# On-chip transposes replace the DRAM round trip for the last chunk's interaction rows, with a reordered step plan and an earlier dense split

A Trainium2 kernel in raw Bass, reviewed for correctness before it was run.

## The reference

~~~python
import numpy as np
import jax
import jax.numpy as jnp
def _softmax(x, axis=-1):
    return jax.nn.softmax(x, axis=axis)
def _gelu(x):
    return jax.nn.gelu(x, approximate=True)
def _silu(x):
    return jax.nn.silu(x)
def _sigmoid(x):
    return jax.nn.sigmoid(x)
def _layernorm(x, axis=-1, eps=1e-05):
    m = jnp.mean(x, axis=axis, keepdims=True)
    v = jnp.var(x, axis=axis, keepdims=True)
    return (x - m) / jnp.sqrt(v + eps)
def _scatter_add(tgt, idx, src, axis=0):
    return tgt.at[idx].add(src)
def _segment_sum(src, seg, n):
    return jax.ops.segment_sum(src, seg, n)
kernel_name = 'mk_dlrm_tower_d1_rec_r8_4ed4d6'
def setup_inputs(seed: int=0):
    np.random.seed(seed)
    _w = jnp.asarray
    def _rec_inputs():
        import jax
        import jax.numpy as jnp
        _tk = jax.random.key(seed)
        ids = jnp.stack([jax.random.randint(jax.random.fold_in(_tk, 200 + f), (2048,), 0, v, jnp.int32) for f, v in enumerate([12500, 1000, 1250, 1000, 1000, 1000, 1000, 12500, 12500, 125000, 1000, 1250, 1000, 12500, 1000, 1250, 1000, 1000, 12500, 12500, 1000, 12500, 12500, 1000, 1250, 1000])], axis=1)
        tbl_0 = 0.05 * jax.random.normal(jax.random.fold_in(_tk, 500 + 0), (12500, 128), jnp.float32)
        tbl_1 = 0.05 * jax.random.normal(jax.random.fold_in(_tk, 500 + 1), (1000, 128), jnp.float32)
        tbl_2 = 0.05 * jax.random.normal(jax.random.fold_in(_tk, 500 + 2), (1250, 128), jnp.float32)
        tbl_3 = 0.05 * jax.random.normal(jax.random.fold_in(_tk, 500 + 3), (1000, 128), jnp.float32)
        tbl_4 = 0.05 * jax.random.normal(jax.random.fold_in(_tk, 500 + 4), (1000, 128), jnp.float32)
        tbl_5 = 0.05 * jax.random.normal(jax.random.fold_in(_tk, 500 + 5), (1000, 128), jnp.float32)
        tbl_6 = 0.05 * jax.random.normal(jax.random.fold_in(_tk, 500 + 6), (1000, 128), jnp.float32)
        tbl_7 = 0.05 * jax.random.normal(jax.random.fold_in(_tk, 500 + 7), (12500, 128), jnp.float32)
        tbl_8 = 0.05 * jax.random.normal(jax.random.fold_in(_tk, 500 + 8), (12500, 128), jnp.float32)
        tbl_9 = 0.05 * jax.random.normal(jax.random.fold_in(_tk, 500 + 9), (125000, 128), jnp.float32)
        tbl_10 = 0.05 * jax.random.normal(jax.random.fold_in(_tk, 500 + 10), (1000, 128), jnp.float32)
        tbl_11 = 0.05 * jax.random.normal(jax.random.fold_in(_tk, 500 + 11), (1250, 128), jnp.float32)
        tbl_12 = 0.05 * jax.random.normal(jax.random.fold_in(_tk, 500 + 12), (1000, 128), jnp.float32)
        tbl_13 = 0.05 * jax.random.normal(jax.random.fold_in(_tk, 500 + 13), (12500, 128), jnp.float32)
        tbl_14 = 0.05 * jax.random.normal(jax.random.fold_in(_tk, 500 + 14), (1000, 128), jnp.float32)
        tbl_15 = 0.05 * jax.random.normal(jax.random.fold_in(_tk, 500 + 15), (1250, 128), jnp.float32)
        tbl_16 = 0.05 * jax.random.normal(jax.random.fold_in(_tk, 500 + 16), (1000, 128), jnp.float32)
        tbl_17 = 0.05 * jax.random.normal(jax.random.fold_in(_tk, 500 + 17), (1000, 128), jnp.float32)
        tbl_18 = 0.05 * jax.random.normal(jax.random.fold_in(_tk, 500 + 18), (12500, 128), jnp.float32)
        tbl_19 = 0.05 * jax.random.normal(jax.random.fold_in(_tk, 500 + 19), (12500, 128), jnp.float32)
        tbl_20 = 0.05 * jax.random.normal(jax.random.fold_in(_tk, 500 + 20), (1000, 128), jnp.float32)
        tbl_21 = 0.05 * jax.random.normal(jax.random.fold_in(_tk, 500 + 21), (12500, 128), jnp.float32)
        tbl_22 = 0.05 * jax.random.normal(jax.random.fold_in(_tk, 500 + 22), (12500, 128), jnp.float32)
        tbl_23 = 0.05 * jax.random.normal(jax.random.fold_in(_tk, 500 + 23), (1000, 128), jnp.float32)
        tbl_24 = 0.05 * jax.random.normal(jax.random.fold_in(_tk, 500 + 24), (1250, 128), jnp.float32)
        tbl_25 = 0.05 * jax.random.normal(jax.random.fold_in(_tk, 500 + 25), (1000, 128), jnp.float32)
        _rk = jax.random.fold_in(_tk, 7)
        r_dense_features = -0.000520686 + 1.00062 * jax.random.normal(jax.random.fold_in(_rk, 101), (2048, 128), jnp.float32)
        W_top1 = 0.0405887 * jax.random.normal(jax.random.fold_in(_tk, 801), (607, 512), jnp.float32)
        W_top2 = 0.0441942 * jax.random.normal(jax.random.fold_in(_tk, 802), (512, 256), jnp.float32)
        W_top3 = 0.0625 * jax.random.normal(jax.random.fold_in(_tk, 803), (256, 1), jnp.float32)
        b_top1 = jnp.zeros((512,), jnp.float32)
        b_top2 = jnp.zeros((256,), jnp.float32)
        return (r_dense_features, ids, tbl_0, tbl_1, tbl_2, tbl_3, tbl_4, tbl_5, tbl_6, tbl_7, tbl_8, tbl_9, tbl_10, tbl_11, tbl_12, tbl_13, tbl_14, tbl_15, tbl_16, tbl_17, tbl_18, tbl_19, tbl_20, tbl_21, tbl_22, tbl_23, tbl_24, tbl_25, W_top1, b_top1, W_top2, b_top2, W_top3)
    r_dense_features, ids, tbl_0, tbl_1, tbl_2, tbl_3, tbl_4, tbl_5, tbl_6, tbl_7, tbl_8, tbl_9, tbl_10, tbl_11, tbl_12, tbl_13, tbl_14, tbl_15, tbl_16, tbl_17, tbl_18, tbl_19, tbl_20, tbl_21, tbl_22, tbl_23, tbl_24, tbl_25, W_top1, b_top1, W_top2, b_top2, W_top3 = _rec_inputs()
    def _L0_rec_setup():
        import jax, jax.numpy as jnp
        import numpy as np
        B, F, D = (2048, 26, 128)
        key = jax.random.key(seed)
        k1, k2 = jax.random.split(key)
        dense_features = jax.random.normal(k1, (B, D), dtype=jnp.float32)
        sparse_values = jax.random.normal(k2, (B, F, D), dtype=jnp.float32)
        return {'dense_features': dense_features, 'sparse_values': sparse_values}
    _L0_rec_all = _L0_rec_setup()
    _L0_rec_in = {k: v for k, v in _L0_rec_all.items() if k in ()}
    del _L0_rec_all
    return {'r_dense_features': r_dense_features, 'ids': ids, 'tbl_0': tbl_0, 'tbl_1': tbl_1, 'tbl_2': tbl_2, 'tbl_3': tbl_3, 'tbl_4': tbl_4, 'tbl_5': tbl_5, 'tbl_6': tbl_6, 'tbl_7': tbl_7, 'tbl_8': tbl_8, 'tbl_9': tbl_9, 'tbl_10': tbl_10, 'tbl_11': tbl_11, 'tbl_12': tbl_12, 'tbl_13': tbl_13, 'tbl_14': tbl_14, 'tbl_15': tbl_15, 'tbl_16': tbl_16, 'tbl_17': tbl_17, 'tbl_18': tbl_18, 'tbl_19': tbl_19, 'tbl_20': tbl_20, 'tbl_21': tbl_21, 'tbl_22': tbl_22, 'tbl_23': tbl_23, 'tbl_24': tbl_24, 'tbl_25': tbl_25, 'W_top1': W_top1, 'b_top1': b_top1, 'W_top2': W_top2, 'b_top2': b_top2, 'W_top3': W_top3}
def reference(r_dense_features, ids, tbl_0, tbl_1, tbl_2, tbl_3, tbl_4, tbl_5, tbl_6, tbl_7, tbl_8, tbl_9, tbl_10, tbl_11, tbl_12, tbl_13, tbl_14, tbl_15, tbl_16, tbl_17, tbl_18, tbl_19, tbl_20, tbl_21, tbl_22, tbl_23, tbl_24, tbl_25, W_top1, b_top1, W_top2, b_top2, W_top3):
    import jax
    import jax.numpy as jnp
    def _L0_rec_ref(dense_features, sparse_values):
        import jax, jax.numpy as jnp
        import numpy as np
        B, F, D = (2048, 26, 128)
        sd = jnp.einsum('bfd,bd->bf', sparse_values, dense_features)
        ss = jnp.einsum('bfd,bgd->bfg', sparse_values, sparse_values)
        iu, ju = jnp.triu_indices(F, k=1)
        pairs = ss[:, iu, ju]
        return jnp.concatenate([dense_features, sd, pairs], axis=1)
    e = jnp.stack([tbl_0[ids[:, 0]], tbl_1[ids[:, 1]], tbl_2[ids[:, 2]], tbl_3[ids[:, 3]], tbl_4[ids[:, 4]], tbl_5[ids[:, 5]], tbl_6[ids[:, 6]], tbl_7[ids[:, 7]], tbl_8[ids[:, 8]], tbl_9[ids[:, 9]], tbl_10[ids[:, 10]], tbl_11[ids[:, 11]], tbl_12[ids[:, 12]], tbl_13[ids[:, 13]], tbl_14[ids[:, 14]], tbl_15[ids[:, 15]], tbl_16[ids[:, 16]], tbl_17[ids[:, 17]], tbl_18[ids[:, 18]], tbl_19[ids[:, 19]], tbl_20[ids[:, 20]], tbl_21[ids[:, 21]], tbl_22[ids[:, 22]], tbl_23[ids[:, 23]], tbl_24[ids[:, 24]], tbl_25[ids[:, 25]]], axis=1)
    z = _L0_rec_ref(r_dense_features, e)
    z = z.reshape(z.shape[0], -1)
    h = jnp.concatenate([z, r_dense_features], axis=1)
    h = jnp.maximum(h @ W_top1 + b_top1, 0.0)
    h = jnp.maximum(h @ W_top2 + b_top2, 0.0)
    y = h @ W_top3
    return y
_drawn_inputs = setup_inputs
def setup_inputs(seed=0):
    import zlib
    import numpy as np
    out = dict(_drawn_inputs(seed))
    spreads = {'b_top1': (0.0, 0.1), 'b_top2': (0.0, 0.1)}
    factors = {}
    for name, (base, spread) in spreads.items():
        noise = np.random.default_rng([zlib.crc32(name.encode()), seed]).standard_normal(out[name].shape)
        drawn = base * np.exp(spread * noise) if base else spread * noise
        out[name] = jnp.asarray(drawn.astype(out[name].dtype))
    for name, factor in factors.items():
        out[name] = (out[name] * factor).astype(out[name].dtype)
    return out
~~~

## The kernel before

This version passed the check below.

~~~python
from contextlib import ExitStack
from itertools import accumulate
import concourse.bass as bass
from concourse import mybir
B, F, D = 2048, 26, 128
H1, H2 = 512, 256
NPAIR = F * (F - 1) // 2
ONE_HOT = (1, 3, 4, 5, 6, 10, 12, 14, 16, 17)
ROWS = 1000
GATHERED = tuple(f for f in range(F) if f not in ONE_HOT)
NO, NG = len(ONE_HOT), len(GATHERED)
COLUMNS = GATHERED + ONE_HOT
CH = 256
NCH = B // CH
TILES = CH // 128
GROUPS = CH // 4
FW = F + 1
KT = 8
KP = ROWS // KT
SPLIT = KP // 16 * 16
TILE_W = 128 * FW
ET_TILES = 3
PHASE = (
    "O5 Z0 Z1 G4 G5 G6 G7 X0 Z2 W0 O6 T0 K0 D0 D1 O7 K1 D2 D3 T1 O8 D4 D5 K2 D6 D7 D8 T2 O9 T3 M0 G0 G1 "
    "G2 G3 O0 T4 O1 Y0 T5 O2 O3 T6 O4 T7").split()
LAST = (
    "O5 Z0 Z1 G4 G5 G6 G7 X0 Z2 W0 O6 T0 K0 D0 D1 O7 K1 D2 D3 T1 O8 D4 D5 K2 D6 D7 D8 T2 O9 T3 M0 G0 G1 "
    "G2 G3 T4 Y0 T5 T6 T7").split()
TAIL = (
    "Z0 Z1 Z2 G4 G5 G6 G7 W0 X0 D0 D1 D2 D3 D4 D5 D6 D7 D8 K0 K1 K2 M0 Y0").split()
END = (
    "X0 Z0 K0 Z1 K1 Z2 K2 M0 Y0").split()
AHEAD = 5
LAST_WRITES, LAST_READS = ("SSAA", "SASASASAS")
G_STEPS = 8
def later(kind, n):
    if kind == "O" and n < AHEAD:
        return 1
    if kind in "ZXKMY":
        return -2
    return -1 if kind in "WDZXKMYy" or kind == "G" and n >= G_STEPS // 2 else 0
PLAN = [(step[0].upper(), p + later(step[0], int(step[1:])), int(step[1:])) for p in range(-1, NCH + 2)
        for step in (PHASE if p < NCH - 1 else LAST if p < NCH else TAIL if p == NCH else END)
        if 0 <= p + later(step[0], int(step[1:])) < NCH]
SIZES = (4, 4, 4, 4)
FIELD_AT = list(accumulate(SIZES, initial=0))
TR_TABLES = max(SIZES)
TR_HALF = len(SIZES)
TR_SLOTS = TILES * TR_HALF
PAIRS = (NO + 1) // 2
G_BANKS = 4
G_GROUPS = GROUPS // G_BANKS
ID_RING = 2
OH_RING = 12
ROW_RING = 6
STAGES = 5
def ends_pair(n):
    return n % 2 == 1 or n == NO - 1
STARTED = [x for x in PLAN if x[0] == "T" or x[0] == "O" and x[2] % 2 == 0]
SLOT = {x: i for i, x in enumerate(STARTED)}
EMPTIED = {(kind, c, n - n % 2 if kind == "O" else n): i for i, (kind, c, n) in enumerate(
    x for x in PLAN if x[0] == "T" or x[0] == "O" and ends_pair(x[2]))}
BLOCKS = ((6, 4, 0, 0), (14, 4, 0, 80), (10, 4, 1, 0), (0, 2, 1, 64), (22, 2, 1, 116), (24, 2, 1, 124),
          (2, 2, 2, 0), (4, 2, 2, 48), (18, 4, 2, 92))
KZ = 3
ZW = KZ * 128
W_READY = 1 + 2 * (KZ + 2)
BIAS_ROW = ZW - 1
QUARTERS = 4
ET_BANKS = 4
LANDED = [16 * sum(block[2] == part for block in BLOCKS) for part in range(KZ)]
def z_inputs():
    rows = [-1] * ZW
    for i0, n, part, at in BLOCKS:
        for j in range(i0 + 1, FW):
            for i in range(i0, i0 + n):
                r = part * 128 + at + (j - i0 - 1) * n + i - i0
                if j == F:
                    rows[r] = D + COLUMNS[i]
                elif j > i:
                    a, b = sorted((COLUMNS[i], COLUMNS[j]))
                    rows[r] = D + F + a * (F - 1) - a * (a - 1) // 2 + b - a - 1
    return rows
def rows_use(c, n):
    i = c * TR_SLOTS + n
    landed = sum(16 * SIZES[j % TR_HALF] for j in range(i % ROW_RING, i + 1, ROW_RING))
    return i % ROW_RING, landed
def wait(eng, sem, value):
    if value > 0:
        eng.wait_ge(sem, value)
def dlrm_tower(nc, dense_t, ids_gather, ids_one_hot, tables, w1_dense, w1_z, w2, b2, w3, out):
    f32, f32r, i32 = mybir.dt.float32, mybir.dt.float32r, mybir.dt.int32
    ALU, ACT = mybir.AluOpType, mybir.ActivationFunctionType
    ctx = ExitStack()
    with ctx:
        def sb(name, shape, dt=f32):
            return ctx.enter_context(nc.sbuf_tensor(name, shape, dt))
        def banks(name, n):
            return [ctx.enter_context(nc.psum_tensor(f"{name}{i}", [128, 512], f32)) for i in range(n)]
        def sem(name):
            return ctx.enter_context(nc.semaphore(name))
        ident = sb("ident", [128, 128])
        first_row = sb("first_row", [128, 1])
        table_hi = sb("table_hi", [128, NO, KT, D], f32r)
        table_lo = sb("table_lo", [128, NO, KT, D], f32r)
        idx = sb("idx", [128, NCH * TILES * NG], i32)
        rows = sb("rows", [128, ROW_RING, TR_TABLES, D])
        idb = sb("idb", [128, ID_RING, 2, CH], i32)
        one_hot = sb("one_hot", [128, OH_RING, CH], f32r)
        xt = [sb(f"xt{i}", [128, CH]) for i in range(2)]
        et = sb("et", [128, ET_TILES * TILE_W])
        gram = sb("gram", [128, GROUPS * F])
        zt_raw = sb("zt_raw", [128, KZ, CH])
        x_parts = [sb(f"x_{part}", [128, CH], f32r) for part in ("hi", "lo")]
        zt_parts = [sb(f"zt_{part}", [128, KZ, CH], f32r) for part in ("hi", "lo")]
        h1_parts = [sb(f"h1_{part}", [128, H1 // 128, CH], f32r) for part in ("hi", "lo")]
        h2 = sb("h2", [128, H2 // 128, CH])
        y = h2[0:1, 0, :]
        spare = et[:, (ET_TILES - 1) * TILE_W:]
        raw = sb("raw", [128, 1024])
        W = KT * D
        staging = [spare[:, i * W:(i + 1) * W] for i in range(3)] + [raw[:, 0:W], gram[:, 0:W]]
        table = [staging[n % STAGES].rearrange("p (k d) -> p k d", k=KT) for n in range(NO)]
        flat_h2, flat_z = [t[:, :, :].rearrange("p a b -> p (a b)") for t in (h2, zt_raw)]
        w1_raw = [flat_h2, flat_z[:, 0:H1], raw[:, 0:H1], spare[:, W:W + H1]]
        w1_again = raw[:, H1:2 * H1]
        w2_raw = spare[:, 0:W]
        w1_parts = [sb(f"w1_{part}", [128, 1 + KZ, H1], f32r) for part in ("hi", "lo")]
        w2_parts = [sb(f"w2_{part}", [128, H1 // 128, H2], f32r) for part in ("hi", "lo")]
        w3s = sb("w3s", [128, H2 // 128])
        b2s = sb("b2s", [128, H2 // 128])
        gram_rows = nc.dram_tensor("gram_rows", (F, F, QUARTERS, GROUPS), f32).ap()
        et_ps = banks("et_ps", ET_BANKS)
        g_ps = banks("g_ps", 2)
        m_ps = banks("m_ps", 2)
        idx_in = [sem(f"idx_in{i}") for i in range(2)]
        idb_in = [sem(f"idb_in{i}") for i in range(ID_RING)]
        table_in = [sem(f"table_in{n}") for n in range(NO)]
        xt_in = [sem(f"xt_in{i}") for i in range(2)]
        w_in = [sem(f"w_in{i}") for i in range(KZ + 3)]
        consts = sem("consts")
        table_hi_done = sem("table_hi_done")
        table_lo_done = sem("table_lo_done")
        w_ready = sem("w_ready")
        one_set = sem("one_set")
        z_in = [sem(f"z_in{n}") for n in range(KZ)]
        written = sem("written")
        g_cleared = sem("g_cleared")
        rows_in = [sem(f"rows_in{j}") for j in range(ROW_RING)]
        oh_ready = sem("oh_ready")
        oh_used = sem("oh_used")
        t_done = sem("t_done")
        et_copied = sem("et_copied")
        xt_copied = sem("xt_copied")
        g_done = sem("g_done")
        g_copied = sem("g_copied")
        zt_hi_done = sem("zt_hi_done")
        zt_split = sem("zt_split")
        x_hi_done = sem("x_hi_done")
        x_split = sem("x_split")
        h1_sums = sem("h1_sums")
        h1_hi_done = sem("h1_hi_done")
        h1_split = sem("h1_split")
        h2_sums = sem("h2_sums")
        h2_done = sem("h2_done")
        y_sums = sem("y_sums")
        y_copied = sem("y_copied")
        y_out = sem("y_out")
        waits_apart = sem("waits_apart")
        block = ctx.enter_context(nc.Block())
        def apart(eng):
            eng.sem_inc(waits_apart, 1)
        def et_tile(tile):
            return et[:, tile % ET_TILES * TILE_W:(tile % ET_TILES + 1) * TILE_W]
        def et_fields(tile, f, n):
            return et_tile(tile).rearrange("d (b f) -> d f b", f=FW)[:, f:f + n, :]
        def write_gram(eng, c, name):
            writes = [q for q in range(QUARTERS) if name == (LAST_WRITES[q] if c == NCH - 1 else "S")]
            if writes:
                eng.wait_ge(g_copied, (c + 1) * G_BANKS)
                for part in range(KZ):
                    wait(eng, z_in[part], c * LANDED[part])
            for q in writes:
                src = gram[32 * q + 1:32 * q + FW, :].rearrange("j (i g) -> j i g", i=F)
                eng.dma_start(gram_rows[:, :, q, :], src).then_inc(written, 16)
        def read_block(eng, c, n, name):
            i0, width, part, at = BLOCKS[n]
            if name == (LAST_READS[n] if c == NCH - 1 else "S"):
                eng.wait_ge(written, (c + 1) * 16 * QUARTERS)
                wait(eng, zt_split, c * KZ)
                if part == KZ - 1:
                    eng.wait_ge(one_set, 1)
                src = gram_rows[i0:F, i0:i0 + width].rearrange("j i q g -> j i (q g)")
                eng.dma_start(zt_raw[at:at + width * (F - i0), part, :], src).then_inc(z_in[part], 16)
        @block.sync
        def _(sp):
            def load_ids(pair):
                c, i = divmod(pair, PAIRS)
                before, half = divmod(pair - ID_RING, PAIRS)
                wait(sp, oh_ready, (before * NO + min(2 * half + 2, NO)) * KT)
                n = min(2, NO - 2 * i)
                src = ids_one_hot[c:c + 1, 2 * i:2 * i + n, :]
                sp.dma_start(idb[:, pair % ID_RING, 0:n, :], src.broadcast_to([128, n, CH]))\
                    .then_inc(idb_in[pair % ID_RING], 16)
            def load_dense(c):
                wait(sp, xt_copied, c - 1)
                wait(sp, x_split, c - 1)
                sp.dma_start(xt[c % 2][:, :], dense_t[:, c * CH:(c + 1) * CH]).then_inc(xt_in[c % 2], 16)
            first = TILES * NG
            sp.dma_start(idx[:, 0:first], ids_gather[:, 0:first]).then_inc(idx_in[0], 16)
            load_ids(0)
            for n, f in enumerate(ONE_HOT):
                if n >= STAGES:
                    sp.wait_ge(table_lo_done, n - STAGES + 1)
                src = tables[f].rearrange("(p k) d -> p k d", k=KT)
                sp.dma_start(table[n][0:SPLIT], src[0:SPLIT]).then_inc(table_in[n], 16)
                sp.dma_start(table[n][SPLIT:KP], src[SPLIT:KP]).then_inc(table_in[n], 16)
                if n == 1:
                    load_ids(1)
                if n == 4:
                    load_dense(0)
                if n in (5, 7, NO - 1):
                    load_ids({5: 2, 7: 3}.get(n, PAIRS - 1))
            loaded = PAIRS
            sp.dma_start(idx[:, first:], ids_gather[:, first:]).then_inc(idx_in[1], 16)
            load_dense(1)
            sp.wait_ge(table_lo_done, 9)
            sp.dma_start(w1_raw[0], w1_dense[0:D, :]).then_inc(w_in[0], 16)
            sp.dma_start(w1_again, w1_dense[D:, :]).then_inc(w_in[0], 16)
            for k in range(KZ):
                sp.dma_start(w1_raw[1 + k], w1_z[k * 128:(k + 1) * 128, :]).then_inc(w_in[1 + k], 16)
            sp.dma_start(w2_raw.rearrange("p (k n) -> p k n", n=H2), w2.rearrange("(k p) n -> p k n", p=128))\
                .then_inc(w_in[KZ + 1], 16)
            sp.dma_start(b2s[:, :], b2).then_inc(w_in[KZ + 2], 16)
            sp.dma_start(w3s[:, :], w3).then_inc(w_in[KZ + 2], 16)
            for kind, c, n in PLAN:
                if kind == "O" and ends_pair(n):
                    pair = c * PAIRS + n // 2 + ID_RING
                    if loaded <= pair < NCH * PAIRS:
                        load_ids(pair)
                        if pair % PAIRS == 0 and pair // PAIRS >= 2:
                            load_dense(pair // PAIRS)
                if kind == "W":
                    write_gram(sp, c, "S")
                if kind == "D":
                    read_block(sp, c, n, "S")
        @block.gpsimd
        def _(pool):
            nc.gpsimd.memset(ident[:, :], 0.0).then_inc(consts, 1)
            nc.gpsimd.iota(first_row[:, :], [[0, 1]], base=0, channel_multiplier=KT,
                           allow_small_or_imprecise_dtypes=True).then_inc(consts, 1)
            pool.wait_ge(consts, 2)
            nc.gpsimd.affine_select(out=ident[:, :], in_=ident[:, :], compare_op=ALU.not_equal, fill=1.0,
                                    base=0, pattern=[[-1, 128]], channel_multiplier=1).then_inc(consts, 1)
            pool.wait_ge(idx_in[0], 16)
            for i in range(NCH * TR_SLOTS):
                if i == TR_SLOTS:
                    pool.wait_ge(idx_in[1], 16)
                wait(pool, t_done, i - ROW_RING + 1)
                apart(pool)
                tile, j = divmod(i, TR_HALF)
                for n in range(SIZES[j]):
                    k = FIELD_AT[j] + n
                    nc.gpsimd.indirect_dma_start(
                        out=rows[:, i % ROW_RING, n, :], out_offset=None, in_=tables[GATHERED[k]],
                        in_offset=bass.IndirectOffsetOnAxis(idx[:, tile * NG + k:tile * NG + k + 1], 0))\
                        .then_inc(rows_in[i % ROW_RING], 16)
        @block.scalar
        def _(act):
            def table_hi_part(n):
                act.wait_ge(table_in[n], 32)
                nc.scalar.copy(table_hi[0:KP, n], table[n][0:KP]).then_inc(table_hi_done, 1)
            for n in range(STAGES):
                table_hi_part(n)
            for kind, c, n in PLAN:
                if kind == "O" and n == 0:
                    wait(act, g_done, (c - 1) * G_BANKS + G_BANKS // 2)
                    if c == 1:
                        act.wait_ge(table_lo_done, NO)
                        act.wait_ge(w_ready, W_READY)
                    act.wait_ge(xt_in[c % 2], (c // 2 + 1) * 16)
                    for t in range(TILES):
                        last = nc.scalar.copy(et_fields(TILES * c + t, F, 1)[:, 0, :].rearrange("d (q g) -> d q g", q=4),
                                              xt[c % 2][:, :].rearrange("d (q t g) -> d t q g", q=4, t=TILES)[:, t])
                    last.then_inc(xt_copied, 1)
                if kind == "O" and ends_pair(n):
                    act.wait_ge(oh_used, (c * NO + n + 1) * KT)
                    held = n % 2 + 1
                    src = et_ps[SLOT["O", c, n - n % 2] % ET_BANKS][:, 0:held * CH]\
                        .rearrange("d (f t b) -> d t f b", f=held, t=TILES)
                    for t in range(TILES):
                        last = nc.scalar.copy(et_fields(TILES * c + t, NG + n - n % 2, held), src[:, t])
                    last.then_inc(et_copied, 1)
                if kind == "O" and c == 0 and n + STAGES < NO:
                    table_hi_part(n + STAGES)
                if kind == "T":
                    act.wait_ge(t_done, c * TR_SLOTS + n + 1)
                    tile, j = divmod(c * TR_SLOTS + n, TR_HALF)
                    src = et_ps[SLOT["T", c, n] % ET_BANKS][:, 0:SIZES[j] * 128]
                    nc.scalar.copy(et_fields(tile, FIELD_AT[j], SIZES[j]),
                                   src.rearrange("d (f b) -> d f b", f=SIZES[j])).then_inc(et_copied, 1)
                if kind == "G" and n % 2 == 1:
                    bank = n // 2
                    act.wait_ge(g_done, c * G_BANKS + bank + 1)
                    if c == 0 and n == 1:
                        act.wait_ge(table_lo_done, NO)
                    if c > 0 and n == 1:
                        act.wait_ge(written, c * 16 * QUARTERS)
                    dst = gram[:, :].rearrange("p (f g) -> p g f", f=F)[:, bank * G_GROUPS:(bank + 1) * G_GROUPS, :]
                    src = g_ps[bank % 2][:, 0:G_GROUPS * F].rearrange("p (g f) -> p g f", f=F)
                    nc.scalar.copy(dst, src).then_inc(g_copied, 1)
                if kind == "W":
                    write_gram(act, c, "A")
                if kind == "D":
                    read_block(act, c, n, "A")
                if kind == "Z":
                    act.wait_ge(z_in[n], (c + 1) * LANDED[n])
                    if c == 0:
                        act.wait_ge(w_ready, W_READY)
                    wait(act, h1_sums, 2 * c)
                    nc.scalar.copy(zt_parts[0][:, n, :], zt_raw[:, n, :]).then_inc(zt_hi_done, 1)
                if kind == "K" and n == KZ - 1:
                    if c == 0:
                        act.wait_ge(w_ready, W_READY)
                        act.wait_ge(w_in[KZ + 2], 32)
                    wait(act, h2_sums, c)
                    for half in range(2):
                        act.wait_ge(h1_sums, 2 * c + half + 1)
                        nc.scalar.activation(h1_parts[0][:, 2 * half:2 * half + 2, :],
                                             m_ps[half][:, :].rearrange("p (m b) -> p m b", m=2), ACT.Relu)\
                            .then_inc(h1_hi_done, 1)
                if kind == "M":
                    act.wait_ge(h2_sums, c + 1)
                    wait(act, y_out, c * 16)
                    for m in range(2):
                        last = nc.scalar.activation(h2[:, m, :], m_ps[0][:, m * CH:(m + 1) * CH], ACT.Relu,
                                                    bias=b2s[:, m:m + 1])
                    last.then_inc(h2_done, 1)
                if kind == "Y":
                    act.wait_ge(y_sums, c + 1)
                    nc.scalar.copy(y, m_ps[1][0:1, 0:CH]).then_inc(y_copied, 1)
                    act.wait_ge(y_copied, c + 1)
                    act.dma_start(out[:, c * CH:(c + 1) * CH], y).then_inc(y_out, 16)
            act.wait_ge(y_out, NCH * 16)
        @block.vector
        def _(dve):
            for bank in g_ps:
                nc.vector.memset(bank[:, 0:G_GROUPS * F], 0.0).then_inc(g_cleared, 1)
            def split_parts(parts, src, hi_done, count, done):
                hi, lo = parts
                nc.vector.tensor_copy(hi, src).then_inc(hi_done, 1)
                dve.wait_ge(hi_done, count)
                nc.vector.tensor_tensor(lo, src, hi.bitcast(f32), ALU.subtract).then_inc(done, 1)
            def table_lo_part(n):
                dve.wait_ge(table_hi_done, n + 1)
                nc.vector.tensor_tensor(table_lo[0:KP, n], table[n][0:KP], table_hi[0:KP, n].bitcast(f32),
                                        ALU.subtract).then_inc(table_lo_done, 1)
            def build(unit):
                c, n = divmod(unit, NO)
                pair = c * PAIRS + n // 2
                if n % 2 == 0:
                    dve.wait_ge(idb_in[pair % ID_RING], (pair // ID_RING + 1) * 16)
                for k in range(KT):
                    at = unit * KT + k
                    wait(dve, oh_used, at - OH_RING + 1)
                    nc.vector.tensor_scalar(one_hot[0:KP, at % OH_RING, :], idb[0:KP, pair % ID_RING, n % 2, :],
                                            first_row[0:KP, 0:1], float(k), ALU.subtract, ALU.is_equal)\
                        .then_inc(oh_ready, 1)
                if unit + 1 < NO:
                    table_lo_part(unit + 1)
            def split_x(c):
                wait(dve, h1_sums, 2 * c)
                dve.wait_ge(xt_in[c % 2], (c // 2 + 1) * 16)
                split_parts([t[:, :] for t in x_parts], xt[c % 2][:, :], x_hi_done, c + 1, x_split)
            def split_weights(k):
                if k == 0:
                    dve.wait_ge(w_in[0], 32)
                    nc.vector.tensor_tensor(w1_raw[0], w1_raw[0], w1_again, ALU.add).then_inc(w_ready, 1)
                    dve.wait_ge(w_ready, 1)
                else:
                    dve.wait_ge(w_in[k], 16)
                if k <= KZ:
                    split_parts([t[:, k, :] for t in w1_parts], w1_raw[k], w_ready, 2 * k + 2, w_ready)
                else:
                    split_parts([t[:, :, :] for t in w2_parts], w2_raw.rearrange("p (k n) -> p k n", n=H2),
                                w_ready, 2 * k + 2, w_ready)
            nc.vector.memset(zt_raw[96:128, KZ - 1, :], 1.0).then_inc(one_set, 1)
            dve.wait_ge(consts, 3)
            table_lo_part(0)
            build(0)
            for kind, c, n in PLAN:
                if kind == "O" and c * NO + n + 1 < NCH * NO:
                    build(c * NO + n + 1)
                if kind == "G" and c == 0 and n < 4:
                    for k in ((0, 1), (2,), (3,), (4,))[n]:
                        split_weights(k)
                if kind == "G" and c == 0 and n == G_STEPS - 1:
                    split_x(0)
                if kind == "Z":
                    dve.wait_ge(zt_hi_done, c * KZ + n + 1)
                    nc.vector.tensor_tensor(zt_parts[1][:, n, :], zt_raw[:, n, :], zt_parts[0][:, n, :].bitcast(f32),
                                            ALU.subtract).then_inc(zt_split, 1)
                if kind == "K" and n == KZ - 1:
                    for half in range(2):
                        dve.wait_ge(h1_hi_done, 2 * c + half + 1)
                        hi, lo = [t[:, 2 * half:2 * half + 2, :] for t in h1_parts]
                        nc.vector.scalar_tensor_tensor(lo, m_ps[half][:, :].rearrange("p (m b) -> p m b", m=2), 0.0,
                                                       hi.bitcast(f32), ALU.max, ALU.subtract).then_inc(h1_split, 1)
                    if c + 1 < NCH:
                        split_x(c + 1)
        @block.tensor
        def _(pe):
            pe.wait_ge(consts, 3)
            def first_layer(c, k):
                for m in range(4):
                    for a, b in ((0, 0), (1, 0), (0, 1)):
                        rhs = zt_parts[b][:, k - 1, :] if k else x_parts[b][:, :]
                        last = nc.tensor.matmul(m_ps[m // 2][:, m % 2 * CH:(m % 2 + 1) * CH],
                                                w1_parts[a][:, k, m * 128:(m + 1) * 128], rhs,
                                                start=k == m % 2 == 0 and (a, b) == (0, 0),
                                                stop=k == KZ and m % 2 == 1 and (a, b) == (0, 1))
                    if k == KZ and m % 2 == 1:
                        last.then_inc(h1_sums, 1)
            for kind, c, n in PLAN:
                if (kind == "T" or kind == "O" and n % 2 == 0) and SLOT[kind, c, n] >= ET_BANKS:
                    pe.wait_ge(et_copied, EMPTIED[STARTED[SLOT[kind, c, n] - ET_BANKS]] + 1)
                if kind == "T":
                    place, landed = rows_use(c, n)
                    ps = et_ps[SLOT["T", c, n] % ET_BANKS]
                    pe.wait_ge(rows_in[place], landed)
                    for k in range(SIZES[n % TR_HALF]):
                        last = nc.tensor.transpose(ps[:, k * 128:(k + 1) * 128], rows[:, place, k, :], ident[:, :])
                    last.then_inc(t_done, 1)
                if kind == "O":
                    ps = et_ps[SLOT["O", c, n - n % 2] % ET_BANKS]
                    for k in range(KT):
                        at = (c * NO + n) * KT + k
                        pe.wait_ge(oh_ready, at + 1)
                        for part in (table_hi, table_lo):
                            last = nc.tensor.matmul(ps[:, n % 2 * CH:(n % 2 + 1) * CH], part[0:KP, n, k, :],
                                                    one_hot[0:KP, at % OH_RING, :], start=k == 0 and part is table_hi,
                                                    stop=k == KT - 1 and part is table_lo)
                        last.then_inc(oh_used, 1)
                if kind == "G":
                    bank = n // 2
                    if c == 0 and n == 0:
                        pe.wait_ge(g_cleared, 2)
                    if n % (G_STEPS // 2) == 0:
                        slot = (n // (G_STEPS // 2) + 1) * TR_HALF - 1
                        pe.wait_ge(et_copied, max(EMPTIED["T", c, slot], EMPTIED["O", c, (NO - 1) // 2 * 2]) + 1)
                        pe.wait_ge(xt_copied, c + 1)
                    if n % 2 == 0:
                        wait(pe, g_copied, c * G_BANKS + bank - 1)
                    e = et_tile(TILES * c + n // (G_STEPS // 2))
                    for i in range(GROUPS // G_STEPS):
                        grp = n * GROUPS // G_STEPS + i
                        for q in range(4):
                            at, col = (32 * q + grp % 32) * FW, grp % G_GROUPS * F
                            last = nc.tensor.matmul(g_ps[bank % 2][32 * q:32 * q + FW, col:col + F], e[:, at:at + FW],
                                                    e[:, at:at + F], start=True, stop=True)
                    if n % 2 == 1:
                        last.then_inc(g_done, 1)
                if kind == "X":
                    if c == 0:
                        pe.wait_ge(w_ready, W_READY)
                    pe.wait_ge(x_split, c + 1)
                    wait(pe, h1_split, 2 * c)
                    wait(pe, y_copied, c)
                    first_layer(c, 0)
                if kind == "K":
                    pe.wait_ge(zt_split, c * KZ + n + 1)
                    first_layer(c, n + 1)
                if kind == "M":
                    for m in range(2):
                        for k in range(4):
                            if m == 0 and k == 0:
                                pe.wait_ge(h1_split, 2 * c + 1)
                            if m == 0 and k == 2:
                                pe.wait_ge(h1_split, 2 * c + 2)
                            for a, b in ((0, 0), (1, 0), (0, 1)):
                                last = nc.tensor.matmul(m_ps[0][:, m * CH:(m + 1) * CH],
                                                        w2_parts[a][:, k, m * 128:(m + 1) * 128],
                                                        h1_parts[b][:, k, :],
                                                        start=k == 0 and (a, b) == (0, 0),
                                                        stop=k == 3 and (a, b) == (0, 1))
                    last.then_inc(h2_sums, 1)
                if kind == "Y":
                    pe.wait_ge(h2_done, c + 1)
                    for k in range(H2 // 128):
                        last = nc.tensor.matmul(m_ps[1][0:1, 0:CH], w3s[:, k:k + 1], h2[:, k, :],
                                                start=k == 0, stop=k == H2 // 128 - 1)
                    last.then_inc(y_sums, 1)
def kernel(**inputs):
    import numpy as np
    import concourse.bacc as bacc
    from concourse.bass_utils import run_bass_kernel_spmd
    nc = bacc.Bacc("TRN2", target_bir_lowering=False, num_devices=1)
    arrays = {}
    def give(name, a):
        a = np.ascontiguousarray(a)
        arrays[name] = a
        return nc.dram_tensor(name, a.shape, mybir.dt.from_np(a.dtype), kind="ExternalInput").ap()
    ids = np.asarray(inputs["ids"])
    gather = ids[:, list(GATHERED)].reshape(NCH, QUARTERS, TILES, 32, NG).transpose(1, 3, 0, 2, 4)\
        .reshape(128, NCH * TILES * NG)
    one_hot = ids[:, list(ONE_HOT)].reshape(NCH, QUARTERS, TILES, 32, NO).transpose(0, 4, 2, 1, 3).reshape(NCH, NO, CH)
    w1 = np.asarray(inputs["W_top1"])
    z_rows = np.array(z_inputs())
    w1_z = np.zeros((ZW, H1), w1.dtype)
    w1_z[z_rows >= 0] = w1[z_rows[z_rows >= 0]]
    w1_z[BIAS_ROW] = np.asarray(inputs["b_top1"])
    args = [
        give("dense_t", np.asarray(inputs["r_dense_features"]).T),
        give("ids_gather", gather),
        give("ids_one_hot", one_hot),
        [give(f"tbl_{f}_in", np.asarray(inputs[f"tbl_{f}"])) for f in range(F)],
        give("w1_dense", np.concatenate([w1[:D], w1[D + F + NPAIR:]])),
        give("w1_z", w1_z),
        give("w2", np.asarray(inputs["W_top2"])),
        give("b2", np.asarray(inputs["b_top2"]).reshape(H2 // 128, 128).T),
        give("w3", np.asarray(inputs["W_top3"]).reshape(H2 // 128, 128).T),
    ]
    out = nc.dram_tensor("out", (1, B), mybir.dt.float32, kind="ExternalOutput").ap()
    dlrm_tower(nc, *args, out)
    r = run_bass_kernel_spmd(nc, [arrays], core_ids=[0])
    return r.results[0]["out"].reshape(B, 1)
~~~

## The change

For the last of the eight chunks, the Gram values no longer travel through the `gram_rows` DRAM scratch. The tensor engine transposes `gram` by column groups, ScalarE and VectorE copy the pieces into row order in an idle `et` slot (`turned`), and a second set of transposes puts the finished z rows into PSUM, where the hi/lo split reads them.
The step plan is rearranged so that chunk 6's top MLP runs inside `LAST` and the pipeline ends one phase earlier. The split of the dense features moves to step `K0` and is released by a new semaphore, `x_used`. The dense loads move to `O6`, and the copy of the dense field into `et` moves to `O1`.

~~~diff
--- before.py
+++ after.py
@@ -20,28 +20,25 @@
 SPLIT = KP // 16 * 16
 TILE_W = 128 * FW
 ET_TILES = 3
 PHASE = (
-    "O5 Z0 Z1 G4 G5 G6 G7 X0 Z2 W0 O6 T0 K0 D0 D1 O7 K1 D2 D3 T1 O8 D4 D5 K2 D6 D7 D8 T2 O9 T3 M0 G0 G1 "
-    "G2 G3 O0 T4 O1 Y0 T5 O2 O3 T6 O4 T7").split()
+    "O5 Z0 Z1 G4 X0 G5 T0 O6 G6 Z2 K0 O7 G7 W0 T1 K1 O8 D0 D1 D2 T2 D3 D4 D5 O9 T3 D6 D7 D8 K2 G0 O0 G1 "
+    "M0 G2 T4 Y0 G3 O1 T5 O2 O3 T6 O4 T7").split()
 LAST = (
-    "O5 Z0 Z1 G4 G5 G6 G7 X0 Z2 W0 O6 T0 K0 D0 D1 O7 K1 D2 D3 T1 O8 D4 D5 K2 D6 D7 D8 T2 O9 T3 M0 G0 G1 "
-    "G2 G3 T4 Y0 T5 T6 T7").split()
+    "O5 Z0 Z1 G4 X0 G5 T0 O6 G6 Z2 K0 O7 G7 W0 T1 K1 O8 D0 D1 D2 T2 D3 D4 D5 O9 T3 D6 D7 D8 K2 G0 T4 G1 "
+    "M0 G2 T5 Y0 G3 z0 z1 x0 k0 z2 k1 k2 T6 m0 y0 T7").split()
 TAIL = (
-    "Z0 Z1 Z2 G4 G5 G6 G7 W0 X0 D0 D1 D2 D3 D4 D5 D6 D7 D8 K0 K1 K2 M0 Y0").split()
-END = (
-    "X0 Z0 K0 Z1 K1 Z2 K2 M0 Y0").split()
+    "G4 G5 x0 G6 G7 A0 A1 A2 A3 V0 A4 A5 z0 V1 A6 V2 z1 k0 z2 k1 k2 m0 y0").split()
 AHEAD = 5
-LAST_WRITES, LAST_READS = ("SSAA", "SASASASAS")
 G_STEPS = 8
 def later(kind, n):
     if kind == "O" and n < AHEAD:
         return 1
     if kind in "ZXKMY":
         return -2
-    return -1 if kind in "WDZXKMYy" or kind == "G" and n >= G_STEPS // 2 else 0
-PLAN = [(step[0].upper(), p + later(step[0], int(step[1:])), int(step[1:])) for p in range(-1, NCH + 2)
-        for step in (PHASE if p < NCH - 1 else LAST if p < NCH else TAIL if p == NCH else END)
+    return -1 if kind in "WDAVZXKMYzxkmy" or kind == "G" and n >= G_STEPS // 2 else 0
+PLAN = [(step[0].upper(), p + later(step[0], int(step[1:])), int(step[1:])) for p in range(-1, NCH + 1)
+        for step in (PHASE if p < NCH - 1 else LAST if p < NCH else TAIL)
         if 0 <= p + later(step[0], int(step[1:])) < NCH]
 SIZES = (4, 4, 4, 4)
 FIELD_AT = list(accumulate(SIZES, initial=0))
 TR_TABLES = max(SIZES)
@@ -65,11 +62,16 @@
 KZ = 3
 ZW = KZ * 128
 W_READY = 1 + 2 * (KZ + 2)
 BIAS_ROW = ZW - 1
+BLOCKS_END = ZW - 4
 QUARTERS = 4
 ET_BANKS = 4
 LANDED = [16 * sum(block[2] == part for block in BLOCKS) for part in range(KZ)]
+LAST_GROUPS = (((6, 7, 8, 9), (0,), "A"), ((14, 15, 16, 17), (1,), "V"), ((10, 11, 12, 13), (2,), "A"),
+               ((0, 1, 22, 23), (3, 4), "V"), ((24, 25, 2, 3), (5, 6), "V"), ((4, 5), (7,), "A"),
+               ((18, 19, 20, 21), (8,), "V"))
+LAST_OF_PART = (1, 4, 6)
 def z_inputs():
     rows = [-1] * ZW
     for i0, n, part, at in BLOCKS:
         for j in range(i0 + 1, FW):
@@ -143,8 +145,13 @@
         table_lo_done = sem("table_lo_done")
         w_ready = sem("w_ready")
         one_set = sem("one_set")
         z_in = [sem(f"z_in{n}") for n in range(KZ)]
+        a_done = sem("a_done")
+        a_copied_act = sem("a_copied_act")
+        a_copied_dve = sem("a_copied_dve")
+        ones_turned = sem("ones_turned")
+        v_done = sem("v_done")
         written = sem("written")
         g_cleared = sem("g_cleared")
         rows_in = [sem(f"rows_in{j}") for j in range(ROW_RING)]
         oh_ready = sem("oh_ready")
@@ -157,8 +164,9 @@
         zt_hi_done = sem("zt_hi_done")
         zt_split = sem("zt_split")
         x_hi_done = sem("x_hi_done")
         x_split = sem("x_split")
+        x_used = sem("x_used")
         h1_sums = sem("h1_sums")
         h1_hi_done = sem("h1_hi_done")
         h1_split = sem("h1_split")
         h2_sums = sem("h2_sums")
@@ -173,26 +181,41 @@
         def et_tile(tile):
             return et[:, tile % ET_TILES * TILE_W:(tile % ET_TILES + 1) * TILE_W]
         def et_fields(tile, f, n):
             return et_tile(tile).rearrange("d (b f) -> d f b", f=FW)[:, f:f + n, :]
-        def write_gram(eng, c, name):
-            writes = [q for q in range(QUARTERS) if name == (LAST_WRITES[q] if c == NCH - 1 else "S")]
-            if writes:
-                eng.wait_ge(g_copied, (c + 1) * G_BANKS)
-                for part in range(KZ):
-                    wait(eng, z_in[part], c * LANDED[part])
-            for q in writes:
+        def write_gram(eng, c):
+            eng.wait_ge(g_copied, (c + 1) * G_BANKS)
+            for part in range(KZ):
+                wait(eng, z_in[part], c * LANDED[part])
+            for q in range(QUARTERS):
                 src = gram[32 * q + 1:32 * q + FW, :].rearrange("j (i g) -> j i g", i=F)
                 eng.dma_start(gram_rows[:, :, q, :], src).then_inc(written, 16)
-        def read_block(eng, c, n, name):
+        def read_block(eng, c, n):
             i0, width, part, at = BLOCKS[n]
-            if name == (LAST_READS[n] if c == NCH - 1 else "S"):
-                eng.wait_ge(written, (c + 1) * 16 * QUARTERS)
-                wait(eng, zt_split, c * KZ)
-                if part == KZ - 1:
-                    eng.wait_ge(one_set, 1)
-                src = gram_rows[i0:F, i0:i0 + width].rearrange("j i q g -> j i (q g)")
-                eng.dma_start(zt_raw[at:at + width * (F - i0), part, :], src).then_inc(z_in[part], 16)
+            eng.wait_ge(written, (c + 1) * 16 * QUARTERS)
+            wait(eng, zt_split, c * KZ)
+            if part == KZ - 1:
+                eng.wait_ge(one_set, 1)
+            src = gram_rows[i0:F, i0:i0 + width].rearrange("j i q g -> j i (q g)")
+            eng.dma_start(zt_raw[at:at + width * (F - i0), part, :], src).then_inc(z_in[part], 16)
+        turned = et_tile(TILES * NCH - 3)[0:GROUPS, 0:QUARTERS * ZW].rearrange("g (q r) -> g q r", q=QUARTERS)
+        def last_z(part):
+            return (g_ps + et_ps[ET_BANKS - 1:])[part][:, 0:CH]
+        def a_copies(name, n):
+            return sum(who == name for _, _, who in LAST_GROUPS[:n + 1])
+        def await_turned(eng, n):
+            wait(eng, a_copied_act, a_copies("A", n))
+            wait(eng, a_copied_dve, a_copies("V", n))
+        def copy_group(copy, n, done):
+            columns, blocks, _ = LAST_GROUPS[n]
+            for block in blocks:
+                i0, width, part, at = BLOCKS[block]
+                src = et_ps[n % ET_BANKS][0:GROUPS, columns.index(i0) * 128:(columns.index(i0) + width) * 128]\
+                    .rearrange("g (i q j) -> g q j i", i=width, q=QUARTERS)[:, :, i0 + 1:FW, :]
+                rows_at = part * 128 + at
+                last = copy(turned[:, :, rows_at:rows_at + width * (F - i0)]
+                            .rearrange("g q (j i) -> g q j i", i=width), src)
+            last.then_inc(done, 1)
         @block.sync
         def _(sp):
             def load_ids(pair):
                 c, i = divmod(pair, PAIRS)
@@ -237,14 +260,14 @@
                 if kind == "O" and ends_pair(n):
                     pair = c * PAIRS + n // 2 + ID_RING
                     if loaded <= pair < NCH * PAIRS:
                         load_ids(pair)
-                        if pair % PAIRS == 0 and pair // PAIRS >= 2:
-                            load_dense(pair // PAIRS)
+                if kind == "O" and n == 6 and 1 <= c < NCH - 1:
+                    load_dense(c + 1)
                 if kind == "W":
-                    write_gram(sp, c, "S")
+                    write_gram(sp, c)
                 if kind == "D":
-                    read_block(sp, c, n, "S")
+                    read_block(sp, c, n)
         @block.gpsimd
         def _(pool):
             nc.gpsimd.memset(ident[:, :], 0.0).then_inc(consts, 1)
             nc.gpsimd.iota(first_row[:, :], [[0, 1]], base=0, channel_multiplier=KT,
@@ -272,9 +295,9 @@
                 nc.scalar.copy(table_hi[0:KP, n], table[n][0:KP]).then_inc(table_hi_done, 1)
             for n in range(STAGES):
                 table_hi_part(n)
             for kind, c, n in PLAN:
-                if kind == "O" and n == 0:
+                if kind == "O" and n == 1:
                     wait(act, g_done, (c - 1) * G_BANKS + G_BANKS // 2)
                     if c == 1:
                         act.wait_ge(table_lo_done, NO)
                         act.wait_ge(w_ready, W_READY)
@@ -308,18 +331,21 @@
                         act.wait_ge(written, c * 16 * QUARTERS)
                     dst = gram[:, :].rearrange("p (f g) -> p g f", f=F)[:, bank * G_GROUPS:(bank + 1) * G_GROUPS, :]
                     src = g_ps[bank % 2][:, 0:G_GROUPS * F].rearrange("p (g f) -> p g f", f=F)
                     nc.scalar.copy(dst, src).then_inc(g_copied, 1)
-                if kind == "W":
-                    write_gram(act, c, "A")
-                if kind == "D":
-                    read_block(act, c, n, "A")
+                if kind == "A" and LAST_GROUPS[n][2] == "A":
+                    act.wait_ge(a_done, n + 1)
+                    copy_group(nc.scalar.copy, n, a_copied_act)
                 if kind == "Z":
-                    act.wait_ge(z_in[n], (c + 1) * LANDED[n])
+                    if c == NCH - 1:
+                        act.wait_ge(v_done, n + 1)
+                    else:
+                        act.wait_ge(z_in[n], (c + 1) * LANDED[n])
                     if c == 0:
                         act.wait_ge(w_ready, W_READY)
                     wait(act, h1_sums, 2 * c)
-                    nc.scalar.copy(zt_parts[0][:, n, :], zt_raw[:, n, :]).then_inc(zt_hi_done, 1)
+                    src = last_z(n) if c == NCH - 1 else zt_raw[:, n, :]
+                    nc.scalar.copy(zt_parts[0][:, n, :], src).then_inc(zt_hi_done, 1)
                 if kind == "K" and n == KZ - 1:
                     if c == 0:
                         act.wait_ge(w_ready, W_READY)
                         act.wait_ge(w_in[KZ + 2], 32)
@@ -368,9 +394,9 @@
                         .then_inc(oh_ready, 1)
                 if unit + 1 < NO:
                     table_lo_part(unit + 1)
             def split_x(c):
-                wait(dve, h1_sums, 2 * c)
+                wait(dve, x_used, c)
                 dve.wait_ge(xt_in[c % 2], (c // 2 + 1) * 16)
                 split_parts([t[:, :] for t in x_parts], xt[c % 2][:, :], x_hi_done, c + 1, x_split)
             def split_weights(k):
                 if k == 0:
@@ -395,20 +421,27 @@
                     for k in ((0, 1), (2,), (3,), (4,))[n]:
                         split_weights(k)
                 if kind == "G" and c == 0 and n == G_STEPS - 1:
                     split_x(0)
+                if kind == "K" and n == 0 and c + 1 < NCH:
+                    split_x(c + 1)
                 if kind == "Z":
                     dve.wait_ge(zt_hi_done, c * KZ + n + 1)
-                    nc.vector.tensor_tensor(zt_parts[1][:, n, :], zt_raw[:, n, :], zt_parts[0][:, n, :].bitcast(f32),
+                    src = last_z(n) if c == NCH - 1 else zt_raw[:, n, :]
+                    nc.vector.tensor_tensor(zt_parts[1][:, n, :], src, zt_parts[0][:, n, :].bitcast(f32),
                                             ALU.subtract).then_inc(zt_split, 1)
+                if kind == "A" and n == 0:
+                    dve.wait_ge(a_done, 1)
+                    nc.vector.memset(turned[:, :, BLOCKS_END:ZW], 1.0).then_inc(ones_turned, 1)
+                if kind == "A" and LAST_GROUPS[n][2] == "V":
+                    dve.wait_ge(a_done, n + 1)
+                    copy_group(nc.vector.tensor_copy, n, a_copied_dve)
                 if kind == "K" and n == KZ - 1:
                     for half in range(2):
                         dve.wait_ge(h1_hi_done, 2 * c + half + 1)
                         hi, lo = [t[:, 2 * half:2 * half + 2, :] for t in h1_parts]
                         nc.vector.scalar_tensor_tensor(lo, m_ps[half][:, :].rearrange("p (m b) -> p m b", m=2), 0.0,
                                                        hi.bitcast(f32), ALU.max, ALU.subtract).then_inc(h1_split, 1)
-                    if c + 1 < NCH:
-                        split_x(c + 1)
         @block.tensor
         def _(pe):
             pe.wait_ge(consts, 3)
             def first_layer(c, k):
@@ -420,8 +453,10 @@
                                                 start=k == m % 2 == 0 and (a, b) == (0, 0),
                                                 stop=k == KZ and m % 2 == 1 and (a, b) == (0, 1))
                     if k == KZ and m % 2 == 1:
                         last.then_inc(h1_sums, 1)
+                if k == 0:
+                    last.then_inc(x_used, 1)
             for kind, c, n in PLAN:
                 if (kind == "T" or kind == "O" and n % 2 == 0) and SLOT[kind, c, n] >= ET_BANKS:
                     pe.wait_ge(et_copied, EMPTIED[STARTED[SLOT[kind, c, n] - ET_BANKS]] + 1)
                 if kind == "T":
@@ -459,8 +494,24 @@
                             last = nc.tensor.matmul(g_ps[bank % 2][32 * q:32 * q + FW, col:col + F], e[:, at:at + FW],
                                                     e[:, at:at + F], start=True, stop=True)
                     if n % 2 == 1:
                         last.then_inc(g_done, 1)
+                if kind == "A":
+                    pe.wait_ge(g_copied, NCH * G_BANKS)
+                    if n >= ET_BANKS:
+                        await_turned(pe, n - ET_BANKS)
+                    for k, i in enumerate(LAST_GROUPS[n][0]):
+                        last = nc.tensor.transpose(et_ps[n % ET_BANKS][0:GROUPS, k * 128:(k + 1) * 128],
+                                                   gram[:, i * GROUPS:(i + 1) * GROUPS], ident[:, :])
+                    last.then_inc(a_done, 1)
+                if kind == "V":
+                    await_turned(pe, LAST_OF_PART[n])
+                    if n == KZ - 1:
+                        pe.wait_ge(ones_turned, 1)
+                    for q in range(QUARTERS):
+                        last = nc.tensor.transpose(last_z(n)[:, q * GROUPS:(q + 1) * GROUPS],
+                                                   turned[:, q, n * 128:(n + 1) * 128], ident[0:GROUPS, 0:GROUPS])
+                    last.then_inc(v_done, 1)
                 if kind == "X":
                     if c == 0:
                         pe.wait_ge(w_ready, W_READY)
                     pe.wait_ge(x_split, c + 1)
~~~

## The check

The check is the build for the chip, then a run in the instruction-level simulator with its race detector on. The run must end, and the outputs must be finite and agree with the reference within bounds. The ways it can end:

A. it passes
B. a data race: two accesses to the same memory (SBUF, PSUM or DRAM) that nothing orders, a PSUM bank conflict among them
C. a semaphore race: a wait that different increments can meet, or an increment or clear that is not ordered with a wait and can change what the wait sees
D. deadlock or hang: instructions wait on each other for ever, whether the build finds the cycle, the simulator stops, or the run times out
E. NaN or inf turns up in an output or on the way
F. wrong values: finite, but they differ from the reference by more than the check allows
G. a read of memory that was never written or still holds another tile's data, or an access out of bounds
H. the build refuses the kernel: no space, an operand or instruction that the hardware rules do not allow, or a check of the builder such as low-precision accumulation
I. the chip stops the program with an error

## The review, before the run

**Plan.** `p` runs from -1 to 8. Z, X, K, M and Y of chunks 0–5 come from uppercase steps (-2), chunk 6 from the lowercase steps of `LAST` (-1), and chunk 7 from `TAIL` (-1). W and D run for chunks 0–6, A and V only for chunk 7. Every T, G, O and D number appears once in `PHASE`.

**`et_ps` under A.** There are 104 started slots, using four banks. Before A0, PE has passed `G4`, which waits for the final `EMPTIED["T", c, 7]`, so every earlier copy out is done. A4, A5 and A6 reuse banks 0, 1 and 2 after `await_turned(pe, n - ET_BANKS)`. That gives act≥1; then act≥1 and dve≥1; then act≥2 and dve≥1, which are exactly the copies of groups 0, 1 and 2.

**V banks.** V0 and V1 overwrite `g_ps[0]` and `g_ps[1]`. PE has already waited for `g_copied` ≥ 32, the last Gram copy. V2 writes `et_ps[3]`, used only by A3, and `LAST_OF_PART[2]` = 6 means act≥3 and dve≥4, so group 3 is out. No engine reads a bank that PE is then writing.

**`turned`.** `et_tile(13)` is slot 1; chunk 7 uses tiles 14 and 15, slots 2 and 0. The last readers of slot 1 are G4–G7 of chunk 6, earlier in PE order than A0. Every writer waits on `a_done`. ScalarE and VectorE write disjoint columns.

**Coverage.** The blocks fill rows 0–128, 0–128 and 0–124 of the three parts. The memset fills 380–384, and V2 waits for `ones_turned`. V0 needs groups 0 and 1; V1 needs groups 2, 3 and 4 (act≥2, dve≥3). No row is read unwritten. Gram rows 27–31 of each quarter are zero from the initial memset.

**Indices.** A gives `[g, k*128 + 32q + j]`. The source view "g q j i" sliced `i0 + 1:FW` has shape [64, 4, F-i0, width], matching the destination. The row is `at + (j-i0-1)*width + i-i0`, as in `z_inputs`. `columns.index(i0)` is right for the two-block groups. V's columns `q*64 + g` match the q, t, g sample order.

**Operands.** The transposes are [128,64]→[64,128] and [64,128]→[128,64] with a 64×64 identity. The copies have three free dimensions, more than this kernel used before but within the 3-D patterns. The z subtraction has one PSUM input.

**`x_used`.** On PE only the k=0 matmuls read `x_parts`, so `wait(dve, x_used, c)` protects them from the rewrite. X precedes K0 for every chunk.

**Dense loads.** Two start up front; `O6` of chunks 1–6 loads 2–7. Each `xt_in` reaches 64, as chunks 6 and 7 need. `load_dense(c+1)` waits for `x_split` ≥ c, produced at `K0(c-2)`, slightly later in the plan (at `G7(0)` for c=1). Nothing between needs a later SP step: `O6` builds unit 10c+7 from a pair loaded at `O3`. For c=1, `build(18)` needs pair 9, loaded at `O5(1)`. No cycle.

**`O1` copy.** It needs `g_done` through G3 of the previous chunk, and `w_ready` = 11 when c=1. `G3` now precedes `O1`, so both hold. It remains ScalarE's first write to the new chunk's tiles. G5(0) still follows the `w_ready` wait, so D(0) cannot overwrite weight staging in `zt_raw`.

**Tail deadlock.** ScalarE runs A0, A2, A5, z0; VectorE runs the memset at A0, then A1, A3, A4, z0, A6. Of the V steps, z0 needs only V0, which needs groups 0 and 1. A6 follows V1, which needs act≥2 and dve≥3, already reachable. V2 then gets A6's copy. It finishes.

**Slot waits.** With O0/T4/O1 interleaved, T6 needs O0's pair, closed at O1; T1 needs O4's, closed at O5. Both are earlier.

**Numerics.** The transposes move the same values; the hi/lo arithmetic is unchanged.

The least trusted place is `copy_group` and `turned`: interleaved writes by two engines through four-dimensional views, including the partition dimension.

A 86%, B 4%, C 1%, D 3%, E 1%, F 2%, G 1%, H 2%, I 0%
Forecast: A

## The result

The version passed the check.

## An earlier try

An earlier version of this change failed with a data race:

~~~text
PsumBankConflict: PSUM bank conflict (core 0): PE WRITE(g_ps0) and the earlier Activation READ(g_ps0) both use PSUM bank 4, partitions 0-31, and nothing orders them: the earlier instruction is Activation instruction #269 and engine PE is only synchronized with Activation instructions through #267. Two engines may not access one 2048-byte PSUM bank within the same 32-partition quadrant at the same time, reads included and whether or not their bytes overlap (here partitions 0-127 on Activation and 0-127 on PE): the bank is one single-ported RAM per partition and the hardware does not arbitrate. On trn2 the NEFF runs to completion and NRT reports TRAINIUM_NC_ERROR_TYPE_PSUM_COLLISION (NRT_EXEC_COMPLETED_WITH_ERR, code 1004), a colliding read can return corrupted data and a colliding Activation or DVE write is mostly dropped; measured for every pairing of a PE write, an Activation read or write and a DVE read or write in one block, clean across quadrants and across banks. Order the two with a semaphore wait, or put them on different banks. (neuron-cc's scheduler fences such pairs, in a pass concourse does not run; Tile serializes the accesses to each PSUM bank.)
[cut]
~~~

From that version to this one:

~~~diff
--- before.py
+++ after.py
@@ -199,7 +199,7 @@
             eng.dma_start(zt_raw[at:at + width * (F - i0), part, :], src).then_inc(z_in[part], 16)
         turned = et_tile(TILES * NCH - 3)[0:GROUPS, 0:QUARTERS * ZW].rearrange("g (q r) -> g q r", q=QUARTERS)
         def last_z(part):
-            return g_ps[part // 2][:, part % 2 * CH:(part % 2 + 1) * CH]
+            return (g_ps + et_ps[ET_BANKS - 1:])[part][:, 0:CH]
         def a_copies(name, n):
             return sum(who == name for _, _, who in LAST_GROUPS[:n + 1])
         def await_turned(eng, n):
~~~

## Which parts matter

Each of these was run through the same check:

- the change without its part at lines 321 to 403 (from `nc.scalar.copy(zt_parts[0][:, n, :], zt_raw[:, n, :]).then_inc(zt_hi_d`) of the kernel before: deadlocked ("DeadlockException: Deadlock detected! / simulate(): machine quiescent with 40 timeline(s) still parked — deadlock: /   core 0 I-1494: parked on SemWait { wait: SyncWait { sync_type: semaphore, id: 148, ant_name: Some("g_done"), wait_mode: sem_ge_imm, wait_value: Some(9), wait_reg: None }, receive_overhead_ns: 4 }")
- the change without its part at lines 409 to 463 (from `if c + 1 < NCH:`) of the kernel before: deadlocked ("DeadlockException: Deadlock detected! / simulate(): machine quiescent with 41 timeline(s) still parked — deadlock: /   core 0 I-1481: parked on SemWait { wait: SyncWait { sync_type: semaphore, id: 145, ant_name: Some("t_done"), wait_mode: sem_ge_imm, wait_value: Some(19), wait_reg: None }, receive_overhead_ns: 8 }")

## Why

The forecast held. The change passes because each new PSUM write waits for the last reader of its whole bank, and because no added or moved wait closes a cycle: most producers come earlier in the plan, and the `x_split` count that the moved `load_dense` waits for at `O6` comes slightly later (`K0`, or `G7` of chunk 0), from steps that need nothing SP does after that wait.

**Banks of the V transposes.** The earlier try decides this place. It placed parts 0 and 1 in the two halves of `g_ps[0]`:

`return g_ps[part // 2][:, part % 2 * CH:(part % 2 + 1) * CH]`

- In `TAIL` the tensor engine runs V0, A4, A5, V1. ScalarE runs the copies of groups 0, 2 and 5, then the z0 copy out of V0's half.
- V1 runs `await_turned(pe, LAST_OF_PART[n])` with `LAST_OF_PART[1]` = 4, which asks for `a_copied_act` ≥ 2, the copy of group 2.
- The z0 copy comes two copies later, and nothing made PE wait for it.
- The report says PE was synchronized through Activation #267 and the read was #269. The gap of two fits this count if only copies are numbered there, which is an inference.
- The columns were disjoint, but the bank was shared.

The passing version gives each part its own bank with `return (g_ps + et_ps[ET_BANKS - 1:])[part][:, 0:CH]`.

- V0 and V1 use `g_ps[0]` and `g_ps[1]`, whose Gram copies are covered by `pe.wait_ge(g_copied, NCH * G_BANKS)`.
- V2 uses `et_ps[3]`. It waits for three ScalarE and four VectorE group copies, which is all seven, so group 3 has left that bank.

**Group counts.** Group 4 carries rows of part 1 (block 5) and part 2 (block 6), so `LAST_OF_PART[1]` must be at least 4. A value of 3 would let V1 read rows 124–127 of part 1 before their copy is ordered (not run).

**The dense split, call site.** One run left out the part that adds `split_x(c + 1)` at `K0` but kept the removal of the old call at `K2`.

- Only `split_x(0)` was left, so `x_split` stopped at 1.
- In phase 2, `O6` of chunk 2 comes first. SP runs `load_dense(3)` there, whose `wait(sp, x_split, c - 1)` needs 2, so SP stops before `O7` loads pair 15.
- Next in that phase, at `O9`, VectorE builds unit 30, which needs pair 15.
- Next, the tensor engine reaches `O0` of chunk 3, which needs unit 30 and precedes `G1` of chunk 2.
- ScalarE then waits at `G1` for `g_done` ≥ 2·4+0+1 = 9, the printed value.

**The dense split, release.** The other run left out the part from `if c + 1 < NCH:`, which holds `last.then_inc(x_used, 1)` and the tensor engine's A and V steps.

- In phase 2, VectorE reaches `K0` of chunk 0 first. It stops in `split_x(1)` at `wait(dve, x_used, c)`, before `O7` of chunk 2 builds unit 28.
- `O8` comes later, and the tensor engine needs unit 28 there.
- `T2` of chunk 2 comes after that, so the nineteenth `t_done` never arrives.
- Both ScalarE at that `T2` (2·8+2+1) and the GpSimd loop at i = 24 wait for 19. The line does not say which of them it shows.

**`turned`.** It lies in `et` slot 1 (tile 13). That tile's last readers are G4–G7 of chunk 6, before A0 in the tensor engine's order. Every writer waits on `a_done`.

**What is not settled.** Each left-out part bundles several edits, and both runs stopped in phase 2, well before `TAIL`. They say nothing of the A and V path by itself. The two full chains rest on counting, since only one parked wait is printed for each. The row layout of `copy_group` rests on the passing comparison and on index arithmetic.

## On a chip

Nothing shown ran on a chip. The Trainium skill's page "PSUM — Partial Sum Buffer" says that hardware does not arbitrate a bank × quadrant collision, so the clean pass there rests on the simulator's race detector and on the semaphore waits in the code. Whether the new plan is faster, and how float32r sums compare on silicon, is left open.

## The review in hindsight

The forecast was right. The step that decided it was the "V banks" paragraph, which checked each transpose target as a whole bank: `g_ps[0]` and `g_ps[1]` against the last Gram copy, and `et_ps[3]` against group 3. The earlier try failed on that very ground, with two parts sharing `g_ps[0]`.

The "Tail deadlock" paragraph also listed ScalarE's order as A0, A2, A5, z0. That is the order that shows why V1's wait for two ScalarE copies would not have covered a z0 read in the same bank.

The `x_used` and "Dense loads" paragraphs checked the two links that the left-out runs broke: the release of the `x_parts` rewrite, and the supply of `x_split` to `load_dense`.

One real weakness is the choice of the least trusted place. The review named the views in `copy_group` and `turned`, and no run shown failed there. The shown failures were bank placement and the chain of the dense split, which its own paragraphs had already closed.

## What to carry to other kernels

When a PSUM bank is given a second use, ask which engine still reads or writes any byte of that bank, not only the columns about to be written; the earlier try failed with disjoint halves of one bank. Compare the count a wait asks for with the position of that read in the reader's instruction order, since a wait for an earlier copy says nothing about a later one. When a step moves and gets a new release semaphore, check that the call, its removal and the increment arrive together: either one-sided edit here hung within a few chunks.
